# A change to a kernel

A Trainium2 kernel in raw Bass. Each change is traced through the code before it is run; then its result is given, and at the end why.

## The inputs

From the reference program:

~~~python
kernel_name = 'mk_conv_preact_d2_conv_nchw512_r2_324dd7'
~~~

The reference program's inputs, by name, type and shape:

~~~text
x: float32 [4, 256, 32, 32]
L0_conv_h_qkv_w: float32 [256, 384]
L0_conv_h_proj_w: float32 [128, 128]
L0_conv_h_proj_b: float32 [128]
L0_conv_l_q_w: float32 [256, 128]
L0_conv_l_kv_w: float32 [256, 256]
L0_conv_l_proj_w: float32 [128, 128]
L0_conv_l_proj_b: float32 [128]
L1_conv_weight: float32 [256, 256, 3, 3]
L1_conv_bias: float32 [256]
L1_conv_mask_weight: float32 [256]
L1_conv_filter: float32 [256, 1]
~~~

## The kernel

This version passes the check below. Parts that the changes do not touch are left out, as marked.

~~~python
from contextlib import ExitStack
import concourse.bass as bass
from concourse import mybir
F32 = mybir.dt.float32
F32R = mybir.dt.float32r
I32 = mybir.dt.int32
ALU = mybir.AluOpType
ACT = mybir.ActivationFunctionType
AX_X = mybir.AxisListType.X
P = 128
B, C, H, W = 4, 256, 32, 32
KT = C // P
HW = H * W
WS = 2
NW = WS * WS
HG, WG = H // WS, W // WS
G = HG * WG
HALF = 512
HEADS, HD = 4, 32
SCALE = HD ** -0.5
MT = G // P
LT = HEADS * MT
SC = 3 * HD
SM = SC + 2
NB = HW // P
TAPS = 9
PADW = W + 2
GROUP = 8
EPS = 1e-5
ROUND = 12582912.0
MAGIC = 0x5F3759DF
IX_SUM = float(W * H * (H + 1) // 2)
LIN = 2.0 / (H - 1)
C_ID, C_GRP, C_HEAD, C_ONE = 0, P, 2 * P, 2 * P + HD
C_IX = C_ONE + HD
C_POS = C_IX + H
C_ALL = C_POS + H
SEL_COLS = NW * P
WQ, WK, WV, WLQ, WLK, WLV = (P * i for i in range(6))
WCOLS = 6 * P
LA_SLOT = (0, 1, 2, 0, 1, 2, 0, 1)
ST_SLOT = (0, 1, 0, 1, 1, 2, 0, 1)
PB_SLOT = (0, 1, 2, 0)
GROUPS = 2 * KT
CONV_MM = KT * TAPS * 3
PAIR = 2 * CONV_MM
FRONT = (0, 10, 0, 0, 15, 5, 30, 6, 6, 8, 4, 12, 12)
REST = (8, 3, 10, 4, 6, 8)
N_GN, N_MASK, N_SOFT, N_POOL = 20, 17, 7, 4
GN_SENT, SOFT_READ = 4, 2
def wait_count(eng, sem, n):
    if not (isinstance(n, int) and n <= 0):
        eng.wait_ge(sem, n)
class Chain:
    def __init__(self, eng, sem, length, image):
        self.eng, self.sem, self.base, self.length, self.n = eng, sem, image * length, length, 0
# ... lines 57 to 61 left out
def build(nc, x, wqkv, whp, wlp, bh, bl, cw, cb, mw, filt, consts, selectors, out):
    with ExitStack() as ctx:
        def sb(name, shape, dt=F32):
            return ctx.enter_context(nc.sbuf_tensor(name, shape, dt))
        def sem(name):
            return ctx.enter_context(nc.semaphore(name))
        xy = sb("xy", [P, B * KT * HW])
        cst = sb("cst", [P, C_ALL])
        sel = sb("sel", [P, NW, P], F32R)
        w_hi = sb("w_hi", [P, KT, WCOLS], F32R)
        w_lo = sb("w_lo", [P, KT, WCOLS], F32R)
# ... lines 73 to 76 left out
        cbias = sb("cbias", [P, KT])
        mwf = sb("mwf", [P, 3, KT])
        xn = sb("xn", [P, KT, HW])
        xn_hi = sb("xn_hi", [P, KT, HW], F32R)
# ... lines 81 to 84 left out
        q_w = sb("q_w", [P, HW])
        k_w = sb("k_w", [P, HW])
        v_w = sb("v_w", [P, HW])
        qs = sb("qs", [P, HEADS, HW], F32R)
        ks = sb("ks", [P, HEADS, G], F32R)
        lv = sb("lv", [P, MT, P])
        probs = sb("probs", [P, LT, HW])
        qk = probs[:, LT - NW:LT, :]
        lq_hi, lq_lo = probs[:, 0].bitcast(F32R), probs[:, 1]
        lk_hi, lk_lo = probs[:, 2, 0:G].bitcast(F32R), probs[:, 2, G:2 * G]
        lm_hi, lm_lo = probs[0:NB * HEADS, 3, 0:P].bitcast(F32R), probs[0:NB * HEADS, 3, P:2 * P]
        raw = qk.rearrange("p a b -> p (a b)")
        raw_w = raw[:, 0:KT * WCOLS].rearrange("p (k n) -> p k n", k=KT)
# ... lines 98 to 111 left out
        mv = [sb(f"mv{i}", [P, KT, 2]) for i in range(2)]
        gn = [sb(f"gn{i}", [P, 8, KT]) for i in range(2)]
        rc = sb("rc", [P, KT, 2, H])
        rw = sb("rw", [P, KT, 2, H])
        mu = sb("mu", [P, KT, 2])
        idle = sb("idle", [P, 1])
        sx = gn[1][:, 2:4]
        cps = [ctx.enter_context(nc.psum_tensor(f"cps{i}", [P, HALF], F32)) for i in range(2)]
        slot = [ctx.enter_context(nc.psum_tensor(f"slot{i}", [P, 2, HALF], F32)) for i in range(3)]
        flat = [s[:].rearrange("p a b -> p (a b)") for s in slot]
        x_in = [sem(f"x_in{b}") for b in range(B)]
        w_in, cw_in, c_in = sem("w_in"), sem("cw_in"), sem("c_in")
        out_done = sem("out_done")
        w_ready = sem("w_ready")
        cw_split = sem("cw_split")
        zeroed = sem("zeroed")
        im_free = sem("im_free")
        zeroed_dve = sem("zeroed_dve")
        gn_c = [sem("gn1_c"), sem("gn2_c")]
        gn_pe = [sem("gn1_pe"), sem("gn2_pe")]
        mask_c, soft_c, pool_c = sem("mask_c"), sem("soft_c"), sem("pool_c")
        xhi_ready, xn_ready = sem("xhi_ready"), sem("xn_ready")
# ... lines 134 to 136 left out
        lq_act, lq_dve = sem("lq_act"), sem("lq_dve")
        lk_act, lk_dve = sem("lk_act"), sem("lk_dve")
        stacked, max_stacked = sem("stacked"), sem("max_stacked")
        prod_ready = sem("prod_ready")
        ssum_pe, ssum_sb = sem("ssum_pe"), sem("ssum_sb")
# ... lines 142 to 144 left out
        lmt_pe, lm_dve = sem("lmt_pe"), sem("lm_dve")
        pb_pe, pv_ready = sem("pb_pe"), sem("pv_ready")
        pv_pool, pv_dve = sem("pv_pool"), sem("pv_dve")
        st_pe, st_exp = sem("st_pe"), sem("st_exp")
# ... lines 149 to 155 left out
        block = ctx.enter_context(nc.Block())
        def img(b, k, lo=0, n=HW):
            return xy[:, bass.ds(b * (KT * HW) + (k * HW + lo), n)]
        def run(eng, step):
            step(0, True, False)
            with eng.Fori(1, B - 1) as b:
                step(b, False, False)
            step(B - 1, False, True)
        @block.sync
        def _(sp):
            def load(b):
                for k in range(KT):
                    sp.dma_start(img(b, k), x[b, k]).then_inc(x_in[b], 16)
            for b in range(B - KT):
                load(b)
                if b == 0:
                    sp.dma_start(cst[:], consts).then_inc(c_in, 16)
                    for c0, src in zip((WQ, WLQ, WLK), wqkv):
                        for k in range(KT):
                            sp.dma_start(raw_w[:, k, c0:c0 + src.shape[2]], src[k]).then_inc(w_in, 16)
                    for dst, src in ((raw_sel, selectors), (w_out[:, 0], whp), (w_out[:, 1], wlp), (bias[:, 0:1], bh), (bias[:, 1:2], bl),
                                     (cbias[:], cb), (mwf[:, 0], mw), (mwf[:, 1], filt)):
                        sp.dma_start(dst, src).then_inc(c_in, 16)
                    for k in range(KT):
                        for (c0, c1), to in raw_cw[k]:
                            sp.dma_start(to, cw[k][:, c0:c1]).then_inc(cw_in, 16)
            def store(b, o, count):
                sp.wait_ge(conv_out, count)
                sp.dma_start(out[bass.ds(b, 1), o].rearrange("b p n -> p (b n)"), img(b, o)).then_inc(out_done, 16)
            def stack(count):
                sp.wait_ge(lk_dve, count)
                for i, (q, k) in enumerate(((lq_hi, lk_hi), (lq_lo, lk_hi), (lq_hi, lk_lo))):
                    to = slice(HD * i, HD * (i + 1))
                    sp.dma_start(ks[to].bitcast(F32), k.bitcast(F32)).then_inc(stacked, 16)
                    sp.dma_start(qs[to].bitcast(F32), q.bitcast(F32)).then_inc(stacked, 16)
            def step(b, first, last):
                counts = ((b + 1) * 2, b - 1, (b + 1) * GROUPS - 2, (b + 1) * GROUPS, b + 2)
                if not (first or last):
                    counts = [sp.snap(n) for n in counts]
                max_there, prev, tile_0, tile_1, lo_there = counts
                sp.wait_ge(lm_dve, max_there)
                for i, t in enumerate((lm_hi, lm_lo)):
                    sp.dma_start(qs[SC + i:SC + i + 1].bitcast(F32), t.bitcast(F32)).then_inc(max_stacked, 16)
                if first:
                    for k in range(KT):
                        sp.wait_ge(cw_split, 2 * KT + 2 * (k + 1))
                        load(B - KT + k)
                else:
                    store(prev, 0, tile_0)
                if not last:
                    stack(lo_there)
                if not first:
                    store(prev, 1, tile_1)
            stack(1)
            run(sp, step)
            for o in range(KT):
                store(B - 1, o, B * GROUPS + 2 * (o + 1))
            sp.wait_ge(out_done, B * KT * 16)
        CONST_LOADS = 9 * 16
        STACK, MAX_STACK = 6 * 16, 2 * 16
        @block.gpsimd
        def _(pool):
            def mask_sum(b, pooled):
                pool.wait_ge(mask_c, (b + 1) * N_MASK)
                pool.wait_ge(pool_c, pooled * N_POOL)
                for k in range(KT):
                    nc.gpsimd.tensor_tensor(mask[:, k].rearrange("p (h w) -> p h w", h=H),
                                            rw[:, k, 0].unsqueeze(2).to_broadcast([P, H, W]),
                                            rw[:, k, 1].unsqueeze(1).to_broadcast([P, H, W]),
                                            ALU.add).then_inc(msum, 1)
            def products(b, keys):
                for j in keys:
                    nc.gpsimd.tensor_tensor(
                        qk[:, j].rearrange("p (n w) -> p n w", n=NW),
                        q_w[:].rearrange("p (n w) -> p n w", n=NW),
                        k_w[:, j * G:(j + 1) * G].unsqueeze(1).to_broadcast([P, NW, G]),
                        ALU.mult).then_inc(prod_ready, 1)
            def split_conv_weights():
                pool.wait_ge(cw_in, 2 * KT * 16)
                pieces = [(k * TAPS * C, cols, src) for k in range(KT) for cols, src in raw_cw[k]]
                for base, (c0, c1), src in pieces:
                    nc.gpsimd.tensor_scalar(cw_hi[:, base + c0:base + c1], src, 1.0, 0.0, ALU.mult,
                                            ALU.add).then_inc(cw_split, 1)
                for i, (base, (c0, c1), src) in enumerate(pieces):
                    pool.wait_ge(cw_split, 2 * KT + i)
                    nc.gpsimd.tensor_tensor(cw_lo[:, base + c0:base + c1], src, cw_hi[:, base + c0:base + c1].bitcast(F32),
                                            ALU.subtract).then_inc(cw_split, 1)
            def step(b, first, last):
                pool.wait_ge(qkv_sb, b * 3 + 2)
                wait_count(pool, lpv_pe, b)
                products(b, range(NW))
                if first:
                    split_conv_weights()
                else:
                    mask_sum(b - 1, b + 1)
                for j in (0, 2):
                    pool.wait_ge(pv_ready, b * NW + j + 2)
                    nc.gpsimd.tensor_tensor(qk[:, j], qk[:, j], qk[:, j + 1], ALU.add).then_inc(pv_pool, 1)
            nc.gpsimd.memset(im_hi[:].bitcast(F32), 0.0).then_inc(zeroed, 1)
            pool.wait_ge(zeroed, 1)
            nc.gpsimd.memset(im_lo[:].bitcast(F32), 0.0).then_inc(im_free, 1)
            pool.wait_ge(w_ready, 5)
            run(pool, step)
            mask_sum(B - 1, B)
        @block.scalar
        def _(act):
            def normalise(b):
                act.wait_ge(gn_c[0], (b + 1) * N_GN)
                wait_count(act, xlo_ready, b * KT)
                wait_count(act, pool_c, b * N_POOL)
                for k in range(KT):
                    src = img(b, k).rearrange("p (hg a wg b) -> p a b hg wg", hg=HG, a=WS, wg=WG, b=WS)
                    for t, ready in ((xn_hi, xhi_ready), (xn, xn_ready)):
                        dst = t[:, k].rearrange("p (a b hg wg) -> p a b hg wg", a=WS, b=WS, hg=HG)
                        for a in range(WS):
                            last = nc.scalar.activation(dst[:, a], src[:, a], ACT.Identity,
                                                        bias=gn[0][:, 6, k:k + 1], scale=gn[0][:, 5, k:k + 1])
                        last.then_inc(ready, 1)
            def projections(b):
                wait_count(act, lpv_pe, b)
                act.wait_ge(proj_pe, b * 5 + 1)
                nc.scalar.copy(lq_hi, flat[0]).then_inc(lq_act, 1)
                act.wait_ge(proj_pe, b * 5 + 2)
                nc.scalar.copy(lk_hi, slot[1][:, 0, 0:G]).then_inc(lk_act, 1)
                nc.scalar.activation(lv[:].rearrange("p a b -> p (a b)"), slot[1][:, 1, 0:MT * P], ACT.Copy,
                                     scale=1.0 / NW).then_inc(lk_act, 1)
                wait_count(act, y_ready, b * KT)
                for i, (s, dst) in enumerate(((2, q_w), (0, k_w), (1, v_w))):
                    act.wait_ge(proj_pe, b * 5 + i + 3)
                    nc.scalar.copy(dst[:], flat[s]).then_inc(qkv_sb, 1)
            def normalise_y(b, normalised):
                act.wait_ge(gn_c[1], (b + 1) * N_GN)
                act.wait_ge(xlo_ready, normalised * KT)
                act.wait_ge(pool_c, normalised * N_POOL)
                for k in range(KT):
                    nc.scalar.activation(xn[:, k], img(b, k), ACT.Identity, bias=gn[1][:, 6, k:k + 1],
                                         scale=gn[1][:, 5, k:k + 1]).then_inc(yn_ready, 1)
            def conv_input(b, k):
                act.wait_ge(masked, b * KT + k + 1)
                inner = im_hi[:, k].rearrange("p (h w) -> p h w", h=PADW)[:, 1:H + 1, 1:W + 1]
                nc.scalar.activation(inner, mask[:, k].rearrange("p (h w) -> p h w", h=H), ACT.Relu).then_inc(im_act, 1)
            def exp_scores(b, tiles):
                for i in tiles:
                    act.wait_ge(st_pe, b * LT + i + 1)
                    nc.scalar.activation(probs[:, i], flat[ST_SLOT[i]], ACT.Exp, scale=SCALE / NW)\
                        .then_inc(st_exp, 1)
            def step(b, first, last):
                if first:
                    normalise(b)
                projections(b)
                if not first:
                    normalise_y(b - 1, b + 1)
                    conv_input(b - 1, 0)
                act.wait_ge(ssum_pe, b + 1)
                nc.scalar.copy(q_w[:], flat[0]).then_inc(ssum_sb, 1)
                act.wait_ge(soft_c, b * N_SOFT + SOFT_READ)
                nc.scalar.activation(s_exp, s_exp, ACT.Exp, scale=SCALE).then_inc(sexp, 1)
                if not first:
                    conv_input(b - 1, 1)
                exp_scores(b, range(LT - NW))
                act.wait_ge(pt_pe, b + 1)
                nc.scalar.copy(p_w, flat[2]).then_inc(pt_act, 1)
                act.wait_ge(pv_dve, b + 1)
                exp_scores(b, range(LT - NW, LT))
                if not last:
                    normalise(b + 1)
            run(act, step)
            normalise_y(B - 1, B)
            for k in range(KT):
                conv_input(B - 1, k)
        @block.vector
        def _(dve):
            def statistics(b, i, meanwhile=None):
                link = Chain(dve, gn_c[i], N_GN, b)
                s, m, g = st[i], mv[i], gn[i]
                for k in range(KT):
                    for half in range(2):
                        last = nc.vector.bn_stats(s[:, k, half], img(b, k, half * HALF, HALF))
                link(last)
                nc.vector.memset(g[:, 7], 0.0)
                for k in range(KT):
                    last = nc.vector.bn_aggr(m[:, k], s[:, k].rearrange("p a b -> p (a b)"))
                link(last)
                link(nc.vector.tensor_tensor(g[:, 2], m[:, :, 0], m[:, :, 0], ALU.mult))
                link(nc.vector.tensor_tensor(m[:, :, 1], m[:, :, 1], g[:, 2], ALU.add))
                if meanwhile:
                    meanwhile()
                dve.wait_ge(gn_pe[i], b + 1)
                src = slot[1 + i][:, 0, 0:2 * KT].rearrange("p (k s) -> p s k", s=2)
                link(nc.vector.tensor_copy(g[:, 0:2], src))
                link(nc.vector.tensor_tensor(g[:, 2], g[:, 0], g[:, 0], ALU.mult))
                link(nc.vector.scalar_tensor_tensor(g[:, 3], g[:, 1], EPS, g[:, 2], ALU.add, ALU.subtract))
                link(nc.vector.tensor_scalar(g[:, 4], g[:, 3], -0.5, None, ALU.mult))
                link(nc.vector.tensor_scalar(g[:, 7].bitcast(I32), g[:, 3].bitcast(I32), 1, None,
                                             ALU.logical_shift_right))
                link(nc.vector.tensor_scalar(g[:, 5].bitcast(I32), g[:, 7].bitcast(I32), -1.0, float(MAGIC),
                                             ALU.mult, ALU.add))
                for _ in range(3):
                    link(nc.vector.tensor_tensor(g[:, 7], g[:, 5], g[:, 5], ALU.mult))
                    link(nc.vector.tensor_tensor(g[:, 7], g[:, 7], g[:, 4], ALU.mult))
                    link(nc.vector.scalar_tensor_tensor(g[:, 5], g[:, 7], 1.5, g[:, 5], ALU.add, ALU.mult))
                link(nc.vector.scalar_tensor_tensor(g[:, 6], g[:, 0], -1.0, g[:, 5], ALU.mult, ALU.mult))
                assert link.n == N_GN
            def split_input(b):
                wait_count(dve, proj_pe, b * 5)
                for k in range(KT):
                    dve.wait_ge(xhi_ready, b * KT + k + 1)
                    dve.wait_ge(xn_ready, b * KT + k + 1)
                    nc.vector.tensor_tensor(xn_lo[:, k], xn[:, k], xn_hi[:, k].bitcast(F32),
                                            ALU.subtract).then_inc(xlo_ready, 1)
            def pooling(b):
                link = Chain(dve, pool_c, N_POOL, b)
                link(nc.vector.tensor_tensor(pool_t, xn[:, :, 0:2 * G], xn[:, :, 2 * G:4 * G], ALU.add))
                link(nc.vector.tensor_tensor(pool_s, pool_t[:, :, 0:G], pool_t[:, :, G:2 * G], ALU.add))
                link(nc.vector.tensor_copy(pool_hi[:], pool_s))
                link(nc.vector.tensor_tensor(pool_lo[:], pool_s, pool_hi[:].bitcast(F32), ALU.subtract))
# ... lines 372 to 377 left out
            def mask_parts(b):
                link = Chain(dve, mask_c, N_MASK, b)
                link.n = 1
                dve.wait_ge(mask_c, b * N_MASK + 1)
                g = gn[1]
                both = [t[:].rearrange("p k s n -> p (k s) n") for t in (rc, rw)]
                m4 = mu[:].rearrange("p k s -> p (k s)")
                link(nc.vector.tensor_tensor(both[1], both[0],
                                             cst[:, C_IX:C_IX + H].unsqueeze(1).to_broadcast([P, 2 * KT, H]), ALU.mult))
                link(nc.vector.tensor_reduce(m4, both[1], AX_X, ALU.add))
                link(nc.vector.tensor_tensor(sx[:, 0], mv[1][:, :, 0], g[:, 0], ALU.subtract))
                link(nc.vector.scalar_tensor_tensor(sx[:, 0], sx[:, 0], float(HW), g[:, 5], ALU.mult, ALU.mult))
                link(nc.vector.tensor_scalar(sx[:, 0], sx[:, 0], 1e-9, None, ALU.max))
                link(nc.vector.reciprocal(sx[:, 1], sx[:, 0]))
                link(nc.vector.tensor_tensor(sx[:, 1], sx[:, 1], g[:, 5], ALU.mult))
                link(nc.vector.scalar_tensor_tensor(mu[:], g[:, 0].unsqueeze(2).to_broadcast([P, KT, 2]), -IX_SUM,
                                                    mu[:], ALU.mult, ALU.add))
                link(nc.vector.tensor_tensor(mu[:], mu[:], sx[:, 1].unsqueeze(2).to_broadcast([P, KT, 2]), ALU.mult))
                link(nc.vector.tensor_scalar(m4, m4, 1.0, float(H), ALU.max, ALU.min))
                link(nc.vector.tensor_scalar(m4, m4, ROUND, -ROUND, ALU.add, ALU.add))
                link(nc.vector.tensor_scalar(m4, m4, LIN, -1.0 - LIN, ALU.mult, ALU.add))
                link(nc.vector.tensor_tensor(both[0], cst[:, C_POS:C_POS + H].unsqueeze(1).to_broadcast([P, 2 * KT, H]),
                                             m4.unsqueeze(2).to_broadcast([P, 2 * KT, H]), ALU.subtract))
                link(nc.vector.scalar_tensor_tensor(both[1], both[0], -1.0, both[0], ALU.mult, ALU.max))
                link(nc.vector.tensor_tensor(rw[:].rearrange("p k s n -> p k (s n)"),
                                             rw[:].rearrange("p k s n -> p k (s n)"),
                                             mwf[:, 2].unsqueeze(2).to_broadcast([P, KT, 2 * H]), ALU.mult))
                link(nc.vector.tensor_scalar(rw[:, :, 0], rw[:, :, 0], 1.0, None, ALU.add))
                assert link.n == N_MASK
# ... lines 407 to 447 left out
                link(nc.vector.tensor_tensor(e, e, s_hi, ALU.subtract))
            def conv_result(b, groups):
                for g in groups:
                    o, half = divmod(g, 2)
                    dve.wait_ge(conv_pe, b * GROUPS + g + 1)
                    dst = img(b, o, half * HALF, HALF)
                    nc.vector.scalar_tensor_tensor(dst, cps[g % 2][:], cbias[:, o:o + 1], dst, ALU.add,
                                                   ALU.add).then_inc(conv_out, 1)
            def residual(b, k, s):
                dve.wait_ge(out_pe, b * 2 + k + 1)
                y = img(b, k).rearrange("p (hg a wg b) -> p a b hg wg", hg=HG, a=WS, wg=WG, b=WS)
                for n in range(NW):
                    dst = y[:, n // WS, n % WS]
                    last = nc.vector.scalar_tensor_tensor(
                        dst, flat[s][:, n * G:(n + 1) * G].rearrange("p (hg wg) -> p hg wg", hg=HG),
                        bias[:, k:k + 1], dst, ALU.add, ALU.add)
                last.then_inc(y_ready, 1)
            def carry():
                nc.vector.memset(idle[:], 0.0)
            def masks(b):
                dve.wait_ge(y_ready, (b + 1) * KT)
                carry()
                statistics(b, 1, lambda: line_sums(b))
            def front(b, older=None, first=False):
                pooled_lo(b)
                if not first:
                    masks(b - 1)
                maxima(b, range(3))
                if not first:
                    mask_parts(b - 1)
                maxima(b, range(3, NB))
                maxima_parts(b)
                if not first:
                    masked_image(b - 1, 0)
                    image_lo(b - 1, 0)
                window_softmax(b)
                if older is not None:
                    conv_result(older, (2, 3))
                if not first:
                    masked_image(b - 1, 1)
                    image_lo(b - 1, 1)
            def step(b, first, last):
                for j in range(NW):
                    dve.wait_ge(pb_pe, b * NW + j + 1)
                    nc.vector.tensor_tensor(
                        qk[:, j].rearrange("p (n w) -> p n w", n=NW),
                        flat[PB_SLOT[j]].rearrange("p (n w) -> p n w", n=NW),
                        v_w[:, j * G:(j + 1) * G].unsqueeze(1).to_broadcast([P, NW, G]),
                        ALU.mult).then_inc(pv_ready, 1)
                if first:
                    dve.wait_ge(x_in[1], KT * 16)
                def window_output():
                    dve.wait_ge(pv_pool, b * 2 + 2)
                    nc.vector.tensor_tensor(q_w[:], qk[:, 0], qk[:, 2], ALU.add).then_inc(pv_dve, 1)
                if last:
                    window_output()
                else:
                    statistics(b + 1, 0, window_output)
                for half in range(2):
                    h = slice(half * HALF, (half + 1) * HALF)
                    dve.wait_ge(lden_pe, b * 2 + half + 1)
                    nc.vector.reciprocal(v_w[:, h], flat[2][:, h]).then_inc(linv, 1)
                residual(b, 0, 1)
                dve.wait_ge(linv, (b + 1) * 2)
                dve.wait_ge(lpv_pe, b + 1)
                nc.vector.tensor_tensor(k_w[:], flat[0], v_w[:], ALU.mult).then_inc(lnorm, 1)
                if not last:
                    split_input(b + 1)
                residual(b, 1, 2)
                if not last:
                    pooling(b + 1)
                if not first:
                    conv_result(b - 1, (0, 1))
                if first:
                    for i in range(B - KT, B):
                        dve.wait_ge(x_in[i], KT * 16)
                if last:
                    masks(b)
                else:
                    front(b + 1, None if first else b - 1)
            dve.wait_ge(x_in[0], KT * 16)
            statistics(0, 0)
            dve.wait_ge(w_in, 3 * KT * 16)
            nc.vector.tensor_copy(w_hi[:], raw_w).then_inc(w_ready, 1)
            dve.wait_ge(w_ready, 1)
            nc.vector.tensor_tensor(w_lo[:], raw_w, w_hi[:].bitcast(F32), ALU.subtract).then_inc(w_ready, 1)
            split_input(0)
            pooling(0)
            dve.wait_ge(c_in, CONST_LOADS)
            nc.vector.tensor_copy(sel[:].rearrange("p a b -> p (a b)"), raw_sel).then_inc(w_ready, 1)
            nc.vector.memset(l_max[:], 0.0).then_inc(zeroed_dve, 1)
            nc.vector.memset(idle[:], 0.0).then_inc(conv_out, GROUPS)
            nc.vector.memset(ks[SC:SM].bitcast(F32), 1.0).then_inc(zeroed_dve, 1)
            nc.vector.scalar_tensor_tensor(mwf[:, 2], mwf[:, 1], 1.0, mwf[:, 0], ALU.is_equal,
                                           ALU.mult).then_inc(w_ready, 1)
            dve.wait_ge(w_ready, 4)
            nc.vector.tensor_scalar(mwf[:, 2], mwf[:, 2], -1.0, None, ALU.mult).then_inc(w_ready, 1)
            dve.wait_ge(w_ready, 5)
            front(0, first=True)
            run(dve, step)
            mask_parts(B - 1)
            masked_image(B - 1, 0)
            image_lo(B - 1, 0)
            conv_result(B - 2, (2, 3))
# ... lines 552 to 555 left out
        def _(pe):
            def mm(dst, lhsT, rhs, start, stop):
                return nc.tensor.matmul(dst, lhsT, rhs, start=start, stop=stop)
            def split_mm(dst, lhsT, rhs, start=True, stop=True):
                mm(dst, lhsT[0], rhs[0], start, False)
                mm(dst, lhsT[0], rhs[1], False, False)
                return mm(dst, lhsT[1], rhs[0], False, stop)
            def halves(i):
                return slice(i * HALF, (i + 1) * HALF)
            class Convolution:
                def __init__(self, b):
                    self.b, self.at = b, 0
                def more(self, n):
                    b = self.b
                    for i in range(self.at, min(self.at + n, GROUPS * CONV_MM)):
                        o, m = divmod(i, PAIR)
                        k, m = divmod(m, CONV_MM)
                        half, m = divmod(m, CONV_MM // KT)
                        tap, part = divmod(m, 3)
                        begin, end = m == 0 and k == 0, m == CONV_MM // KT - 1 and k == KT - 1
                        if m == 0 and half == 0 and o == 0:
                            pe.wait_ge(im_act, b * KT + k + 1)
                            pe.wait_ge(im_dve, b * KT + k + 1)
                        if begin:
                            pe.wait_ge(conv_out, (b + 1) * GROUPS + 2 * (o - 1) + half + 1)
                        dy, dx = divmod(tap, 3)
                        c0 = (k * TAPS + tap) * C + o * P
                        im = (im_hi, im_lo, im_hi)[part][:, k].rearrange("p (h w) -> p h w", h=PADW)
                        y0 = dy + half * (H // 2)
                        ins = mm(cps[half][:].rearrange("p (h w) -> p h w", w=W),
                                 (cw_hi, cw_hi, cw_lo)[part][:, c0:c0 + P],
                                 im[:, y0:y0 + H // 2, dx:dx + W], begin, end)
                        if end:
                            ins.then_inc(conv_pe, 1)
                        elif m == CONV_MM // KT - 1 and half == 1 and o == KT - 1:
                            ins.then_inc(im_free, 1)
                    self.at += n
            class NoConvolution:
                at = 0
                def more(self, n):
                    pass
            def group_means(b, i):
                pe.wait_ge(gn_c[i], b * N_GN + GN_SENT)
                mm(slot[1 + i][:, 0, 0:2 * KT], cst[:, C_GRP:C_GRP + P], mv[i][:].rearrange("p k s -> p (k s)"),
                   True, True).then_inc(gn_pe[i], 1)
            def project(s, c0):
                for i in range(2):
                    for k in range(KT):
                        last = split_mm(slot[s][:, i], (w_hi[:, k, c0:c0 + P], w_lo[:, k, c0:c0 + P]),
                                        (xn_hi[:, k, halves(i)], xn_lo[:, k, halves(i)]), k == 0, k == KT - 1)
                last.then_inc(proj_pe, 1)
            def pooled_scores(b, i):
                h, t = divmod(i, MT)
                for half in range(2):
                    last = mm(slot[ST_SLOT[i]][:, half], ks[0:SM, h, t * P:(t + 1) * P], qs[0:SM, h, halves(half)],
                              True, True)
                last.then_inc(st_pe, 1)
            def by_head(s, lhsT, ready):
                for half in range(2):
                    for t in range(MT):
                        for h in range(HEADS):
                            last = mm(slot[s][HD * h:HD * (h + 1), half], lhsT(t, h), probs[:, h * MT + t, halves(half)],
                                      t == 0, t == MT - 1)
                    if ready is lden_pe or half == 1:
                        last.then_inc(ready, 1)
            def front(b, conv, first=False):
                pe.wait_ge(xhi_ready, (b + 1) * KT)
                pe.wait_ge(xlo_ready, (b + 1) * KT)
                project(0, WLQ)
                pe.wait_ge(pool_c, (b + 1) * N_POOL)
                if not first:
                    pe.wait_ge(y_ready, b * KT - 1)
# ... lines 628 to 630 left out
                for t in range(MT):
                    m = slice(t * P, (t + 1) * P)
                    for k in range(KT):
                        ins = split_mm(slot[1][:, 1, m], (pool_hi[:, k, m], pool_lo[:, k, m]),
                                       (w_hi[:, k, WLV:WLV + P], w_lo[:, k, WLV:WLV + P]), k == 0, k == KT - 1)
                ins.then_inc(proj_pe, 1)
                if not first:
                    pe.wait_ge(y_ready, b * KT)
# ... lines 639 to 649 left out
                for n in range(NB):
                    if n == 0:
                        pe.wait_ge(stacked, (b + 1) * STACK)
                        pe.wait_ge(qkv_sb, b * 3 + 2)
                    elif n == 1:
                        pe.wait_ge(qkv_sb, b * 3 + 3)
                    elif n == 2:
                        if not first:
                            pe.wait_ge(gn_c[1], (b - 1) * N_GN + GN_SENT + 1)
                    else:
                        pe.wait_ge(la_max, b * NB + n - 2)
                    for h in range(HEADS):
                        ins = mm(flat[LA_SLOT[n]][:, h * G:(h + 1) * G], qs[0:SC, h, n * P:(n + 1) * P], ks[0:SC, h],
                                 True, True)
                    ins.then_inc(la_pe, 1)
                    conv.more(FRONT[2 + n])
                pe.wait_ge(la_max, (b + 1) * NB)
                if first:
                    pe.wait_ge(zeroed_dve, 2)
                nc.tensor.transpose(slot[2][:, 0, 0:P], l_max[:], cst[:, C_ID:C_ID + P]).then_inc(lmt_pe, 1)
                conv.more(FRONT[10])
                for j in range(NW):
                    pe.wait_ge(prod_ready, b * NW + j + 1)
                    for half in range(2):
                        ins = mm(slot[0][HD * j:HD * (j + 1), half], cst[:, C_HEAD:C_HEAD + HD], qk[:, j, halves(half)],
                                 True, True)
                ins.then_inc(ssum_pe, 1)
                conv.more(FRONT[11])
                pe.wait_ge(ssum_sb, b + 1)
                pe.wait_ge(lm_dve, (b + 1) * 2)
                for n in range(NB):
                    ins = nc.tensor.transpose(slot[2][:, n // 4, (n % 4) * P:(n % 4 + 1) * P],
                                              q_w[:, n * P:(n + 1) * P], cst[:, C_ID:C_ID + P])
                ins.then_inc(stok_pe, 1)
                conv.more(FRONT[12])
            def rest(b, first, last):
                conv = NoConvolution() if first else Convolution(b - 1)
                conv.more(REST[0])
                pe.wait_ge(max_stacked, (b + 1) * MAX_STACK)
                for i in range(LT - NW):
                    if i >= 2:
                        pe.wait_ge(st_exp, b * LT + i - 1)
                    pooled_scores(b, i)
                    conv.more(REST[1])
                pe.wait_ge(soft_c, (b + 1) * N_SOFT)
                for n in range(NB):
                    ins = nc.tensor.transpose(slot[2][:, n // 4, (n % 4) * P:(n % 4 + 1) * P],
                                              s_soft[:, n].rearrange("p j h -> p (j h)"), cst[:, C_ID:C_ID + P])
                ins.then_inc(pt_pe, 1)
                conv.more(REST[2])
                pe.wait_ge(pt_act, b + 1)
                for j in range(NW):
                    if j < 2:
                        pe.wait_ge(st_exp, b * LT + j + 3)
                    elif j == 3:
                        pe.wait_ge(pv_ready, b * NW + 1)
                    for half in range(2):
                        ins = mm(slot[PB_SLOT[j]][:, half], sel[:, j], p_w[:, halves(half)], True, True)
                    ins.then_inc(pb_pe, 1)
                    conv.more(REST[3])
                for i in range(LT - NW, LT):
                    if i < LT - 1:
                        pe.wait_ge(pv_ready, b * NW + i - 2)
                    else:
                        pe.wait_ge(st_exp, b * LT + 5)
                        if not last:
                            group_means(b + 1, 0)
                            pe.wait_ge(gn_c[0], (b + 1) * N_GN + GN_SENT + 1)
                    pooled_scores(b, i)
                    conv.more(REST[4])
                pe.wait_ge(st_exp, (b + 1) * LT)
                by_head(2, lambda t, h: cst[:, C_ONE:C_ONE + HD], lden_pe)
                pe.wait_ge(pv_dve, b + 1)
                for half in range(2):
                    ins = mm(slot[1][:, half], w_out[:, 0], q_w[:, halves(half)], True, True)
                ins.then_inc(out_pe, 1)
                by_head(0, lambda t, h: lv[:, t, HD * h:HD * (h + 1)], lpv_pe)
                conv.more(REST[5])
                pe.wait_ge(lnorm, b + 1)
                for half in range(2):
                    ins = mm(slot[2][:, half], w_out[:, 1], k_w[:, halves(half)], True, True)
                ins.then_inc(out_pe, 1)
                conv.more(PAIR - conv.at)
                return conv
            def step(b, first, last):
                conv = rest(b, first, last)
                if not last:
                    front(b + 1, conv)
                else:
                    conv.more(CONV_MM // 2)
                    pe.wait_ge(y_ready, B * KT)
                    group_means(b, 1)
                    conv.more(PAIR)
            pe.wait_ge(c_in, CONST_LOADS)
            group_means(0, 0)
            pe.wait_ge(w_ready, 2)
            pe.wait_ge(gn_c[0], N_GN)
            front(0, NoConvolution(), first=True)
            step(0, True, False)
            pe.wait_ge(cw_split, 4 * KT)
            with pe.Fori(1, B - 1) as b:
                step(b, False, False)
# ... lines 752 to 763 left out
        for part in range(2):
# ... lines 765 to 768 left out
def kernel(x, L0_conv_h_qkv_w, L0_conv_h_proj_w, L0_conv_h_proj_b, L0_conv_l_q_w, L0_conv_l_kv_w, L0_conv_l_proj_w,
# ... lines 770 to 787 left out
    t = {n: nc.dram_tensor(n, a.shape, F32, kind="ExternalInput").ap() for n, a in arrays.items()}
    out = nc.dram_tensor("out", (B, KT, P, HW), F32, kind="ExternalOutput").ap()
# ... lines 790 to 794 left out
~~~

## The check

Each version is built for the chip and then run in the instruction-level simulator with its race detector on. The run must end, and the outputs must be finite and agree with the reference within bounds. A version can fail by a data race, a semaphore race, a deadlock, NaN or inf, wrong values, a read of memory that it has not written, or a refusal by the build. The simulator fills memory that was never written with NaN and refuses most reads of bytes that still belong to an earlier tile.

## Change 1, to the kernel above

~~~diff
--- before.py
+++ after.py
@@ -116,11 +116,12 @@
         mu = sb("mu", [P, KT, 2])
         idle = sb("idle", [P, 1])
         sx = gn[1][:, 2:4]
-        cps = [ctx.enter_context(nc.psum_tensor(f"cps{i}", [P, HALF], F32)) for i in range(2)]
+        cps = ctx.enter_context(nc.psum_tensor("cps", [P, 2, HALF], F32))
         slot = [ctx.enter_context(nc.psum_tensor(f"slot{i}", [P, 2, HALF], F32)) for i in range(3)]
         flat = [s[:].rearrange("p a b -> p (a b)") for s in slot]
         x_in = [sem(f"x_in{b}") for b in range(B)]
-        w_in, cw_in, c_in = sem("w_in"), sem("cw_in"), sem("c_in")
+        w_in, cw_in, c_in, cst_in = sem("w_in"), sem("cw_in"), sem("c_in"), sem("cst_in")
+        w_split = sem("w_split")
         out_done = sem("out_done")
         w_ready = sem("w_ready")
         cw_split = sem("cw_split")
@@ -166,10 +167,10 @@
             def load(b):
                 for k in range(KT):
                     sp.dma_start(img(b, k), x[b, k]).then_inc(x_in[b], 16)
+            sp.dma_start(cst[:], consts).then_inc(cst_in, 16)
             for b in range(B - KT):
                 load(b)
                 if b == 0:
-                    sp.dma_start(cst[:], consts).then_inc(c_in, 16)
                     for c0, src in zip((WQ, WLQ, WLK), wqkv):
                         for k in range(KT):
                             sp.dma_start(raw_w[:, k, c0:c0 + src.shape[2]], src[k]).then_inc(w_in, 16)
@@ -182,17 +183,24 @@
             def store(b, o, count):
                 sp.wait_ge(conv_out, count)
                 sp.dma_start(out[bass.ds(b, 1), o].rearrange("b p n -> p (b n)"), img(b, o)).then_inc(out_done, 16)
-            def stack(count):
+            def stack(count, count_k):
+                def rows(to, part, parts):
+                    sp.dma_start(to[HD * part:HD * (part + 1)].bitcast(F32), parts.bitcast(F32)).then_inc(stacked, 16)
+                sp.wait_ge(lq_act, count)
+                rows(qs, 0, lq_hi)
+                rows(qs, 2, lq_hi)
+                sp.wait_ge(lq_dve, count)
+                rows(qs, 1, lq_lo)
+                sp.wait_ge(lk_act, count_k)
+                rows(ks, 0, lk_hi)
+                rows(ks, 1, lk_hi)
                 sp.wait_ge(lk_dve, count)
-                for i, (q, k) in enumerate(((lq_hi, lk_hi), (lq_lo, lk_hi), (lq_hi, lk_lo))):
-                    to = slice(HD * i, HD * (i + 1))
-                    sp.dma_start(ks[to].bitcast(F32), k.bitcast(F32)).then_inc(stacked, 16)
-                    sp.dma_start(qs[to].bitcast(F32), q.bitcast(F32)).then_inc(stacked, 16)
+                rows(ks, 2, lk_lo)
             def step(b, first, last):
-                counts = ((b + 1) * 2, b - 1, (b + 1) * GROUPS - 2, (b + 1) * GROUPS, b + 2)
+                counts = ((b + 1) * 2, b - 1, (b + 1) * GROUPS - 2, (b + 1) * GROUPS, b + 2, b * 2 + 3)
                 if not (first or last):
                     counts = [sp.snap(n) for n in counts]
-                max_there, prev, tile_0, tile_1, lo_there = counts
+                max_there, prev, tile_0, tile_1, parts, parts_k = counts
                 sp.wait_ge(lm_dve, max_there)
                 for i, t in enumerate((lm_hi, lm_lo)):
                     sp.dma_start(qs[SC + i:SC + i + 1].bitcast(F32), t.bitcast(F32)).then_inc(max_stacked, 16)
@@ -203,15 +211,15 @@
                 else:
                     store(prev, 0, tile_0)
                 if not last:
-                    stack(lo_there)
+                    stack(parts, parts_k)
                 if not first:
                     store(prev, 1, tile_1)
-            stack(1)
+            stack(1, 1)
             run(sp, step)
             for o in range(KT):
                 store(B - 1, o, B * GROUPS + 2 * (o + 1))
             sp.wait_ge(out_done, B * KT * 16)
-        CONST_LOADS = 9 * 16
+        CONST_LOADS = 8 * 16
         STACK, MAX_STACK = 6 * 16, 2 * 16
         @block.gpsimd
         def _(pool):
@@ -248,24 +256,26 @@
                     split_conv_weights()
                 else:
                     mask_sum(b - 1, b + 1)
-                for j in (0, 2):
-                    pool.wait_ge(pv_ready, b * NW + j + 2)
-                    nc.gpsimd.tensor_tensor(qk[:, j], qk[:, j], qk[:, j + 1], ALU.add).then_inc(pv_pool, 1)
+                pool.wait_ge(pv_ready, b * NW + 2)
+                nc.gpsimd.tensor_tensor(qk[:, 0], qk[:, 0], qk[:, 1], ALU.add).then_inc(pv_pool, 1)
             nc.gpsimd.memset(im_hi[:].bitcast(F32), 0.0).then_inc(zeroed, 1)
             pool.wait_ge(zeroed, 1)
             nc.gpsimd.memset(im_lo[:].bitcast(F32), 0.0).then_inc(im_free, 1)
-            pool.wait_ge(w_ready, 5)
+            pool.wait_ge(w_split, 1)
+            nc.gpsimd.tensor_tensor(w_lo[:], raw_w, w_hi[:].bitcast(F32), ALU.subtract).then_inc(w_split, 1)
+            pool.wait_ge(w_split, 2)
+            pool.wait_ge(w_ready, 3)
             run(pool, step)
             mask_sum(B - 1, B)
         @block.scalar
         def _(act):
-            def normalise(b):
+            def normalise(b, first=False):
                 act.wait_ge(gn_c[0], (b + 1) * N_GN)
                 wait_count(act, xlo_ready, b * KT)
                 wait_count(act, pool_c, b * N_POOL)
                 for k in range(KT):
                     src = img(b, k).rearrange("p (hg a wg b) -> p a b hg wg", hg=HG, a=WS, wg=WG, b=WS)
-                    for t, ready in ((xn_hi, xhi_ready), (xn, xn_ready)):
+                    for t, ready in ((xn_hi, xhi_ready), (xn, xn_ready))[0:1 if first else 2]:
                         dst = t[:, k].rearrange("p (a b hg wg) -> p a b hg wg", a=WS, b=WS, hg=HG)
                         for a in range(WS):
                             last = nc.scalar.activation(dst[:, a], src[:, a], ACT.Identity,
@@ -301,21 +311,25 @@
                         .then_inc(st_exp, 1)
             def step(b, first, last):
                 if first:
-                    normalise(b)
+                    act.wait_ge(w_in, 3 * KT * 16)
+                    nc.scalar.copy(w_hi[:], raw_w).then_inc(w_split, 1)
+                    normalise(b, first=True)
                 projections(b)
                 if not first:
                     normalise_y(b - 1, b + 1)
                     conv_input(b - 1, 0)
                 act.wait_ge(ssum_pe, b + 1)
-                nc.scalar.copy(q_w[:], flat[0]).then_inc(ssum_sb, 1)
+                scores = cps[:].rearrange("p a b -> p (a b)") if first else flat[0]
+                nc.scalar.copy(q_w[:], scores).then_inc(ssum_sb, 1)
                 act.wait_ge(soft_c, b * N_SOFT + SOFT_READ)
                 nc.scalar.activation(s_exp, s_exp, ACT.Exp, scale=SCALE).then_inc(sexp, 1)
+                exp_scores(b, range(2))
                 if not first:
                     conv_input(b - 1, 1)
-                exp_scores(b, range(LT - NW))
+                exp_scores(b, range(2, LT - NW))
                 act.wait_ge(pt_pe, b + 1)
                 nc.scalar.copy(p_w, flat[2]).then_inc(pt_act, 1)
-                act.wait_ge(pv_dve, b + 1)
+                act.wait_ge(pv_dve, (b + 1) * 2)
                 exp_scores(b, range(LT - NW, LT))
                 if not last:
                     normalise(b + 1)
@@ -341,7 +355,7 @@
                 if meanwhile:
                     meanwhile()
                 dve.wait_ge(gn_pe[i], b + 1)
-                src = slot[1 + i][:, 0, 0:2 * KT].rearrange("p (k s) -> p s k", s=2)
+                src = slot[2][:, 0, 0:2 * KT].rearrange("p (k s) -> p s k", s=2)
                 link(nc.vector.tensor_copy(g[:, 0:2], src))
                 link(nc.vector.tensor_tensor(g[:, 2], g[:, 0], g[:, 0], ALU.mult))
                 link(nc.vector.scalar_tensor_tensor(g[:, 3], g[:, 1], EPS, g[:, 2], ALU.add, ALU.subtract))
@@ -451,7 +465,7 @@
                     o, half = divmod(g, 2)
                     dve.wait_ge(conv_pe, b * GROUPS + g + 1)
                     dst = img(b, o, half * HALF, HALF)
-                    nc.vector.scalar_tensor_tensor(dst, cps[g % 2][:], cbias[:, o:o + 1], dst, ALU.add,
+                    nc.vector.scalar_tensor_tensor(dst, cps[:, g % 2], cbias[:, o:o + 1], dst, ALU.add,
                                                    ALU.add).then_inc(conv_out, 1)
             def residual(b, k, s):
                 dve.wait_ge(out_pe, b * 2 + k + 1)
@@ -496,13 +510,13 @@
                         ALU.mult).then_inc(pv_ready, 1)
                 if first:
                     dve.wait_ge(x_in[1], KT * 16)
-                def window_output():
-                    dve.wait_ge(pv_pool, b * 2 + 2)
-                    nc.vector.tensor_tensor(q_w[:], qk[:, 0], qk[:, 2], ALU.add).then_inc(pv_dve, 1)
-                if last:
-                    window_output()
-                else:
-                    statistics(b + 1, 0, window_output)
+                dve.wait_ge(pv_ready, (b + 1) * NW)
+                nc.vector.tensor_tensor(qk[:, 2], qk[:, 2], qk[:, 3], ALU.add).then_inc(pv_dve, 1)
+                dve.wait_ge(pv_dve, b * 2 + 1)
+                dve.wait_ge(pv_pool, b + 1)
+                nc.vector.tensor_tensor(q_w[:], qk[:, 0], qk[:, 2], ALU.add).then_inc(pv_dve, 1)
+                if not last:
+                    statistics(b + 1, 0)
                 for half in range(2):
                     h = slice(half * HALF, (half + 1) * HALF)
                     dve.wait_ge(lden_pe, b * 2 + half + 1)
@@ -527,10 +541,14 @@
                     front(b + 1, None if first else b - 1)
             dve.wait_ge(x_in[0], KT * 16)
             statistics(0, 0)
-            dve.wait_ge(w_in, 3 * KT * 16)
-            nc.vector.tensor_copy(w_hi[:], raw_w).then_inc(w_ready, 1)
-            dve.wait_ge(w_ready, 1)
-            nc.vector.tensor_tensor(w_lo[:], raw_w, w_hi[:].bitcast(F32), ALU.subtract).then_inc(w_ready, 1)
+            dve.wait_ge(gn_c[0], N_GN)
+            for k in range(KT):
+                src = img(0, k).rearrange("p (hg a wg b) -> p a b hg wg", hg=HG, a=WS, wg=WG, b=WS)
+                dst = xn[:, k].rearrange("p (a b hg wg) -> p a b hg wg", a=WS, b=WS, hg=HG)
+                for a in range(WS):
+                    ins = nc.vector.tensor_scalar(dst[:, a], src[:, a], gn[0][:, 5, k:k + 1], gn[0][:, 6, k:k + 1],
+                                                  ALU.mult, ALU.add)
+                ins.then_inc(xn_ready, 1)
             split_input(0)
             pooling(0)
             dve.wait_ge(c_in, CONST_LOADS)
@@ -540,9 +558,9 @@
             nc.vector.memset(ks[SC:SM].bitcast(F32), 1.0).then_inc(zeroed_dve, 1)
             nc.vector.scalar_tensor_tensor(mwf[:, 2], mwf[:, 1], 1.0, mwf[:, 0], ALU.is_equal,
                                            ALU.mult).then_inc(w_ready, 1)
-            dve.wait_ge(w_ready, 4)
+            dve.wait_ge(w_ready, 2)
             nc.vector.tensor_scalar(mwf[:, 2], mwf[:, 2], -1.0, None, ALU.mult).then_inc(w_ready, 1)
-            dve.wait_ge(w_ready, 5)
+            dve.wait_ge(w_ready, 3)
             front(0, first=True)
             run(dve, step)
             mask_parts(B - 1)
@@ -582,7 +600,7 @@
                         c0 = (k * TAPS + tap) * C + o * P
                         im = (im_hi, im_lo, im_hi)[part][:, k].rearrange("p (h w) -> p h w", h=PADW)
                         y0 = dy + half * (H // 2)
-                        ins = mm(cps[half][:].rearrange("p (h w) -> p h w", w=W),
+                        ins = mm(cps[:, half].rearrange("p (h w) -> p h w", w=W),
                                  (cw_hi, cw_hi, cw_lo)[part][:, c0:c0 + P],
                                  im[:, y0:y0 + H // 2, dx:dx + W], begin, end)
                         if end:
@@ -596,7 +614,7 @@
                     pass
             def group_means(b, i):
                 pe.wait_ge(gn_c[i], b * N_GN + GN_SENT)
-                mm(slot[1 + i][:, 0, 0:2 * KT], cst[:, C_GRP:C_GRP + P], mv[i][:].rearrange("p k s -> p (k s)"),
+                mm(slot[2][:, 0, 0:2 * KT], cst[:, C_GRP:C_GRP + P], mv[i][:].rearrange("p k s -> p (k s)"),
                    True, True).then_inc(gn_pe[i], 1)
             def project(s, c0):
                 for i in range(2):
@@ -618,6 +636,13 @@
                                       t == 0, t == MT - 1)
                     if ready is lden_pe or half == 1:
                         last.then_inc(ready, 1)
+            def window_scores(b, to):
+                for j in range(NW):
+                    pe.wait_ge(prod_ready, b * NW + j + 1)
+                    for half in range(2):
+                        ins = mm(to[HD * j:HD * (j + 1), half], cst[:, C_HEAD:C_HEAD + HD], qk[:, j, halves(half)],
+                                 True, True)
+                ins.then_inc(ssum_pe, 1)
             def front(b, conv, first=False):
                 pe.wait_ge(xhi_ready, (b + 1) * KT)
                 pe.wait_ge(xlo_ready, (b + 1) * KT)
@@ -663,17 +688,15 @@
                                  True, True)
                     ins.then_inc(la_pe, 1)
                     conv.more(FRONT[2 + n])
+                if first:
+                    window_scores(b, cps)
                 pe.wait_ge(la_max, (b + 1) * NB)
                 if first:
                     pe.wait_ge(zeroed_dve, 2)
                 nc.tensor.transpose(slot[2][:, 0, 0:P], l_max[:], cst[:, C_ID:C_ID + P]).then_inc(lmt_pe, 1)
                 conv.more(FRONT[10])
-                for j in range(NW):
-                    pe.wait_ge(prod_ready, b * NW + j + 1)
-                    for half in range(2):
-                        ins = mm(slot[0][HD * j:HD * (j + 1), half], cst[:, C_HEAD:C_HEAD + HD], qk[:, j, halves(half)],
-                                 True, True)
-                ins.then_inc(ssum_pe, 1)
+                if not first:
+                    window_scores(b, slot[0])
                 conv.more(FRONT[11])
                 pe.wait_ge(ssum_sb, b + 1)
                 pe.wait_ge(lm_dve, (b + 1) * 2)
@@ -681,14 +704,15 @@
                     ins = nc.tensor.transpose(slot[2][:, n // 4, (n % 4) * P:(n % 4 + 1) * P],
                                               q_w[:, n * P:(n + 1) * P], cst[:, C_ID:C_ID + P])
                 ins.then_inc(stok_pe, 1)
+                pe.wait_ge(max_stacked, (b + 1) * MAX_STACK)
+                for i in range(2):
+                    pooled_scores(b, i)
                 conv.more(FRONT[12])
             def rest(b, first, last):
                 conv = NoConvolution() if first else Convolution(b - 1)
                 conv.more(REST[0])
-                pe.wait_ge(max_stacked, (b + 1) * MAX_STACK)
-                for i in range(LT - NW):
-                    if i >= 2:
-                        pe.wait_ge(st_exp, b * LT + i - 1)
+                for i in range(2, LT - NW):
+                    pe.wait_ge(st_exp, b * LT + i - 1)
                     pooled_scores(b, i)
                     conv.more(REST[1])
                 pe.wait_ge(soft_c, (b + 1) * N_SOFT)
@@ -712,14 +736,15 @@
                         pe.wait_ge(pv_ready, b * NW + i - 2)
                     else:
                         pe.wait_ge(st_exp, b * LT + 5)
-                        if not last:
-                            group_means(b + 1, 0)
-                            pe.wait_ge(gn_c[0], (b + 1) * N_GN + GN_SENT + 1)
                     pooled_scores(b, i)
                     conv.more(REST[4])
+                if not last:
+                    pe.wait_ge(st_exp, b * LT + LT - 2)
+                    group_means(b + 1, 0)
+                    pe.wait_ge(gn_c[0], (b + 1) * N_GN + GN_SENT + 1)
                 pe.wait_ge(st_exp, (b + 1) * LT)
                 by_head(2, lambda t, h: cst[:, C_ONE:C_ONE + HD], lden_pe)
-                pe.wait_ge(pv_dve, b + 1)
+                pe.wait_ge(pv_dve, (b + 1) * 2)
                 for half in range(2):
                     ins = mm(slot[1][:, half], w_out[:, 0], q_w[:, halves(half)], True, True)
                 ins.then_inc(out_pe, 1)
@@ -740,9 +765,9 @@
                     pe.wait_ge(y_ready, B * KT)
                     group_means(b, 1)
                     conv.more(PAIR)
-            pe.wait_ge(c_in, CONST_LOADS)
+            pe.wait_ge(cst_in, 16)
             group_means(0, 0)
-            pe.wait_ge(w_ready, 2)
+            pe.wait_ge(w_split, 2)
             pe.wait_ge(gn_c[0], N_GN)
             front(0, NoConvolution(), first=True)
             step(0, True, False)
~~~

### Trace

1. The hunks, in order.
   - Allocation: `cps` becomes one PSUM tensor [P, 2, 512]. Semaphores `cst_in` and `w_split` are added.
   - SP loads: `cst` is issued first, on `cst_in`. `CONST_LOADS` goes from 9*16 to 8*16.
   - SP `stack`: six DMAs are gated piece by piece on `lq_act`, `lq_dve`, `lk_act` and `lk_dve`; a count `b * 2 + 3` is added.
   - Pool: only the qk[0]+qk[1] add remains. It makes `w_lo` on `w_split`, and its `w_ready` wait is 3.
   - ACT: makes `w_hi`; the first `normalise` writes only `xn_hi`; the first scores come from `cps`; exp 0 and 1 move earlier; the `pv_dve` count doubles.
   - DVE: group means are read from slot[2]; `cps[:, g % 2]`; it takes the qk[2]+qk[3] add; it writes `xn` for image 0; `w_ready` waits become 2 and 3.
   - PE: `cps[:, half]`; group means in slot[2]; `window_scores`; in `front`, a `max_stacked` wait and pooled scores 0 and 1 before `conv.more(FRONT[12])`; the group-means block in `rest` moves; start-up waits change.

2. PSUM. `cps` takes 2 x 2 KiB and the slots 3 x 4 KiB per partition: 16 KiB, eight banks, as before. Each `cps[:, half]` is one bank, so a matmul of 512 fp32 stays within it.

3. Constants. The remaining `c_in` list is raw_sel, whp, wlp, bh, bl, cb, mw, filt: eight loads, 128. Can DVE read `cst` in `mask_parts` before it lands? DVE passes `dve.wait_ge(gn_pe[0], 1)` first, and the matmul behind that count follows `pe.wait_ge(cst_in, 16)`. PE no longer waits for `c_in`, yet reads `w_out` and `sel` in `rest`. Its `la_max` and `zeroed_dve` waits are met by DVE work placed after `dve.wait_ge(c_in, CONST_LOADS)` and the `sel` copy.

4. Weights. `w_in` reaches 6*16 = 96. ACT copies `w_hi` (`w_split` 1); Pool waits for 1, writes `w_lo` (2), and PE waits for 2. `raw_w` lies in the `qk` bytes that `products` overwrites; Pool has waited for both `w_split` 2 and `w_ready` 3 by then, the latter after the `raw_sel` copy. `w_ready` now gets sel 1, mwf 2, mwf 3, matching the printed waits.

5. `xn` for image 0. DVE waits `gn_c[0]` 20, its own last link, before using rows 5 and 6 as pointer scalars. Each k increments `xn_ready` once, giving 2. ACT adds for image 1 only after `xlo_ready` 2, which follows DVE's waits on `xn_ready`. The output rounds the product separately from the sum; `xn_lo = xn - xn_hi` absorbs that small difference. The operands have three free dimensions and live in SBUF.

6. `stack`. For image 1 (SP b=0): parts = 2, parts_k = 3. ACT increments `lk_act` twice per image, `lk_hi` first, so 3 is `lk_hi` of image 1. Could `rows(qs, 0, ...)` overwrite `qs` while PE still reads it for image 0? ACT's `lq_hi` copy follows `wait_count(act, lpv_pe, b)`, and that count comes after all pooled scores. The writer of `lq_dve` is in omitted lines.

7. Window sum. `pv_dve` is 1 then 2 for image 0, and 3 then 4 for image 1. DVE waits for b*2+1 on its own add and `pv_pool` b+1. Pool touches qk[0] and qk[1], DVE qk[2] and qk[3]: disjoint. ACT and PE wait for (b+1)*2 before overwriting `qk` or reading `q_w`.

8. Group means in slot[2]. In `rest`, score 5 was slot[2]'s last user, and `st_exp` b*8+6 covers its exp. PE then waits for `gn_c[0]` (b+1)*20+5, the DVE copy out, before `by_head(2, ...)` writes the slot. At start-up `gn_c[0]` 20 is waited before `front`. No reader is overtaken.

9. First window scores in `cps`. No convolution has run; ACT reads both banks, and `pe.wait_ge(ssum_sb, b + 1)` precedes any later PE write there. Early scores 0 and 1 use slots 0 and 1. Their last LA tiles are covered by `la_max` (b+1)*NB, and slot 0's window scores by `ssum_sb`.

10. The moved wait: does `pe.wait_ge(max_stacked, (b + 1) * MAX_STACK)` ahead of `conv.more(FRONT[12])` always get its increments?
    - Image 0: SP runs `stack(1, 1)` then the max DMAs of `step(0)`, giving 32.
    - Image 1: SP `step(0)` has no stores; its loads wait for `cw_split` 6 and 8, from Pool after `products(0)`. Then `stack(2, 3)`, then `step(1)` issues the max DMAs, giving 64. `front(1)` on PE can pass.

11. Middle trip, PE `step(1)`: `rest(1)` uses `Convolution(0)` and ends with `conv.more(PAIR - conv.at)`, so `at` = 108 of 216. Then `front(2, conv)`. `FRONT` sums to 0+10+0+0+15+5+30+6+6+8+4+12+12 = 108, so before the last call at most 96 of those are issued (`at` = 204). PE now stops at `max_stacked` >= 3*32 = 96, with matmuls 204 to 215 of image 0 unissued.

12. Which matmul ends group 3? For i = 215: o = 1, k = 1, half = 1, m = 26, so `end` holds and `conv_pe` gets its fourth increment. It lies in the blocked last twelve. `conv_result(0, (2, 3))` waits for `conv_pe` 4, so `conv_out` cannot reach 8 (4 from the idle memset, 4 from image 0).

13. SP at that time: `step(1)` sends the max rows of image 1 (64), does `store(0, 0, 6)`, `stack(3, 5)`, then `store(0, 1, tile_1)` with tile_1 = 2*4 = 8. It stays in `sp.wait_ge(conv_out, 8)`. The rows of image 2 that would raise `max_stacked` to 96 are issued only in SP `step(2)`, behind that wait. So PE waits for SP, SP for DVE's `conv_out`, and DVE for PE's `conv_pe`. In the old code the `max_stacked` wait stood in `rest`, after `FRONT[12]` had been issued.

14. Could an omitted line break the cycle? Parts of `front` are left out, including the calls with FRONT[0] and FRONT[1]. The table sums to exactly the remaining PAIR with each entry used once, so nothing printed suggests that the last twelve go earlier.

15. Weighing. Steps 2 to 9 leave no race, bad count or illegal operand in the printed lines. The circular wait for image 2 depends on no timing: SP, DVE and PE meet it on every schedule. Forecast: the run stops at PE's `max_stacked` wait of 96, a deadlock.

Verdict before the run: it deadlocks (chance of passing: 4 in 100).

### Result

The version deadlocked.

~~~text
DeadlockException: Deadlock detected!
simulate(): machine quiescent with 39 timeline(s) still parked — deadlock:
  core 0 I-235: parked on SemWait { wait: SyncWait { sync_type: semaphore, id: 145, ant_name: Some("pv_ready"), wait_mode: sem_ge_reg, wait_value: None, wait_reg: Some("Pool_tmp_232") }, receive_overhead_ns: 35 }
  core 0 I-2449: parked on SemWait { wait: SyncWait { sync_type: semaphore, id: 132, ant_name: Some("max_stacked"), wait_mode: sem_ge_reg, wait_value: None, wait_reg: Some("PE_tmp_2446") }, receive_overhead_ns: 29 }
~~~

## Trying a fix

Steps 11 to 13 found this fault. The message's PE instruction I-2449, parked on `max_stacked`, is the new wait in `front`; `pv_ready` I-235 is Pool, starved downstream. The last `FRONT[12]` matmuls must be issued before that wait.

~~~diff
--- before.py
+++ after.py
@@ -705,8 +705,8 @@
                                               q_w[:, n * P:(n + 1) * P], cst[:, C_ID:C_ID + P])
                 ins.then_inc(stok_pe, 1)
+                conv.more(FRONT[12])
                 pe.wait_ge(max_stacked, (b + 1) * MAX_STACK)
                 for i in range(2):
                     pooled_scores(b, i)
-                conv.more(FRONT[12])
             def rest(b, first, last):
                 conv = NoConvolution() if first else Convolution(b - 1)
~~~

All 216 matmuls of image 0 now precede the wait for 96, so `conv_pe` reaches 4, `conv_result(0, (2, 3))` raises `conv_out` to 8 and SP sends the rows. ACT posts `sexp` before its early exps, so DVE's softmax likely cannot block this. Scores 0 and 1 still come early. No count or space changes. The remaining risk is a race or cycle in left-out lines that the deadlock hid. Chance of passing: 85 in 100.

The patched version passed the check.

The run confirms that issuing `FRONT[12]` before the `max_stacked` wait ends the deadlock; the patched version was not run on a chip. The patch cures the fault. It gives up those twelve matmuls as queued work behind scores 0 and 1, which still precede `REST[0]`. "must be issued before that wait" is too strong: SP could instead send image b + 1's maxima ahead of `store(prev, 1, tile_1)`.

## Why change 1 failed

An engine passes its instructions in program order, so a wait may not stand ahead of work on which its own increments depend. Before the change, the wait stood in `rest`, behind the whole convolution of the older image. A chip would hang too: no engine can supply the missing increments, and the Trainium skill's page on debugging hangs lists unsatisfiable semaphore waits as a cause (not run).

The trace in hindsight. Steps 11 to 13 decided it and hold. The recount adds that `conv_out` stops at 7: 4 preset plus 3 from image 0.

Step 14 rested on the left-out part of `front`, where the FRONT[0] and FRONT[1] calls are only inferred from the table's sum of 108. The deadlock on `max_stacked` supports that inference. Step 6 left the writer of `lq_dve` open; the patched version keeps those waits and passes, which supports them in the simulator only.

To carry over. When a wait moves ahead of work already queued on an engine, follow the awaited semaphore to its issuing queue and check that nothing before the increment there, a store for instance, needs the work now held back. Do this for a middle trip, since the waits of images 0 and 1 are met here.
